# A change to a kernel

A Trainium2 kernel in Tile for eight cores. Each change is traced through the code before it is run; then its result is given, and at the end why.

## The reference

~~~python
import numpy as np
import jax
import jax.numpy as jnp
def _softmax(x, axis=-1):
    return jax.nn.softmax(x, axis=axis)
def _gelu(x):
    return jax.nn.gelu(x, approximate=True)
def _silu(x):
    return jax.nn.silu(x)
def _sigmoid(x):
    return jax.nn.sigmoid(x)
def _layernorm(x, axis=-1, eps=1e-05):
    m = jnp.mean(x, axis=axis, keepdims=True)
    v = jnp.var(x, axis=axis, keepdims=True)
    return (x - m) / jnp.sqrt(v + eps)
def _scatter_add(tgt, idx, src, axis=0):
    return tgt.at[idx].add(src)
def _segment_sum(src, seg, n):
    return jax.ops.segment_sum(src, seg, n)
kernel_name = 'mk_seq_preln_d1_jaxref_r8_34f60e'
def setup_float32(seed: int=0):
    np.random.seed(seed)
    _w = jnp.asarray
    def _L0_attn_setup():
        import jax, jax.numpy as jnp
        import numpy as np
        EPS = 1e-05
        NUM_HEADS = 16
        FEATURE_DIM = 16
        CHUNK = 64
        def _phi(x):
            f = x.shape[-1]
            return (x[..., :, None] * x[..., None, :]).reshape(*x.shape[:-1], f * f)
        key = jax.random.key(0)
        ks = jax.random.split(key, 5)
        b, l, d = (4, 256, 128)
        h, f = (NUM_HEADS, FEATURE_DIM)
        hd = d // h
        scale = 0.02
        return {'hidden_states': jax.random.normal(ks[0], (b, l, d), jnp.float32), 'Wq': jax.random.normal(ks[1], (d, h * f), jnp.float32) * scale, 'Wk': jax.random.normal(ks[2], (d, h * f), jnp.float32) * scale, 'Wv': jax.random.normal(ks[3], (d, h * hd), jnp.float32) * scale, 'Wo': jax.random.normal(ks[4], (h * hd, d), jnp.float32) * scale}
    _L0_attn_in = _L0_attn_setup()
    def _L0_ffn_setup():
        import jax, jax.numpy as jnp
        import numpy as np
        B, S, D, E, K = (4, 256, 128, 8, 2)
        H = 4 * D
        key = jax.random.key(0)
        ks = jax.random.split(key, 4)
        sc = lambda n: 1.0 / np.sqrt(n)
        return {'x': jax.random.normal(ks[0], (B, S, D), jnp.float32), 'gate_w': jax.random.normal(ks[1], (D, E), jnp.float32) * sc(D), 'gate_b': jnp.zeros((E,), jnp.float32), 'w1': jax.random.normal(ks[2], (E, D, H), jnp.float32) * sc(D), 'b1': jnp.zeros((E, H), jnp.float32), 'w2': jax.random.normal(ks[3], (E, H, D), jnp.float32) * sc(H), 'b2': jnp.zeros((E, D), jnp.float32)}
    _L0_ffn_in = _L0_ffn_setup()
    _d = {'L0_attn_hidden_states': _L0_attn_in['hidden_states'], 'L0_attn_Wq': _L0_attn_in['Wq'], 'L0_attn_Wk': _L0_attn_in['Wk'], 'L0_attn_Wv': _L0_attn_in['Wv'], 'L0_attn_Wo': _L0_attn_in['Wo'], 'L0_ffn_gate_w': _L0_ffn_in['gate_w'], 'L0_ffn_gate_b': _L0_ffn_in['gate_b'], 'L0_ffn_w1': _L0_ffn_in['w1'], 'L0_ffn_b1': _L0_ffn_in['b1'], 'L0_ffn_w2': _L0_ffn_in['w2'], 'L0_ffn_b2': _L0_ffn_in['b2']}
    _x0 = _d['L0_attn_hidden_states']
    _d['L0_attn_hidden_states'] = jax.random.normal(jax.random.fold_in(jax.random.key(0), 1), (16, 256, 128), dtype=_x0.dtype)
    del _x0
    return _d
def reference_float32(L0_attn_hidden_states, L0_attn_Wq, L0_attn_Wk, L0_attn_Wv, L0_attn_Wo, L0_ffn_gate_w, L0_ffn_gate_b, L0_ffn_w1, L0_ffn_b1, L0_ffn_w2, L0_ffn_b2):
    def _L0_attn_ref(hidden_states, Wq, Wk, Wv, Wo):
        import jax, jax.numpy as jnp
        import numpy as np
        EPS = 1e-05
        NUM_HEADS = 16
        FEATURE_DIM = 16
        CHUNK = 64
        def _phi(x):
            f = x.shape[-1]
            return (x[..., :, None] * x[..., None, :]).reshape(*x.shape[:-1], f * f)
        b, l, d = hidden_states.shape
        h, f = (NUM_HEADS, FEATURE_DIM)
        hd = d // h
        q = (hidden_states @ Wq).reshape(b, l, h, f).transpose(0, 2, 1, 3)
        k = (hidden_states @ Wk).reshape(b, l, h, f).transpose(0, 2, 1, 3)
        v = (hidden_states @ Wv).reshape(b, l, h, hd).transpose(0, 2, 1, 3)
        q = q * f ** (-0.5)
        n = l // CHUNK
        qc = q.reshape(b, h, n, CHUNK, f)
        kc = k.reshape(b, h, n, CHUNK, f)
        vc = v.reshape(b, h, n, CHUNK, hd)
        phi_q = _phi(qc)
        phi_k = _phi(kc)
        mask = jnp.tril(jnp.ones((CHUNK, CHUNK), dtype=q.dtype))
        def step(carry, inp):
            S, z = carry
            pq, pk, qi, ki, vi = inp
            inter_o = jnp.einsum('bhcf,bhfd->bhcd', pq, S)
            inter_z = jnp.einsum('bhcf,bhf->bhc', pq, z)
            A = jnp.einsum('bhcf,bhsf->bhcs', qi, ki) ** 2 * mask
            intra_o = jnp.einsum('bhcs,bhsd->bhcd', A, vi)
            intra_z = A.sum(-1)
            o = (inter_o + intra_o) / (inter_z + intra_z + EPS)[..., None]
            S = S + jnp.einsum('bhcf,bhcd->bhfd', pk, vi)
            z = z + pk.sum(2)
            return ((S, z), o)
        f2 = f * f
        S0 = jnp.zeros((b, h, f2, hd), q.dtype)
        z0 = jnp.zeros((b, h, f2), q.dtype)
        xs = (jnp.moveaxis(phi_q, 2, 0), jnp.moveaxis(phi_k, 2, 0), jnp.moveaxis(qc, 2, 0), jnp.moveaxis(kc, 2, 0), jnp.moveaxis(vc, 2, 0))
        _, o = jax.lax.scan(step, (S0, z0), xs)
        o = jnp.moveaxis(o, 0, 2).reshape(b, h, l, hd)
        o = o.transpose(0, 2, 1, 3).reshape(b, l, h * hd)
        return o @ Wo
    def _L0_ffn_ref(x, gate_w, gate_b, w1, b1, w2, b2):
        import jax, jax.numpy as jnp
        import numpy as np
        B, S, D, E, K = (4, 256, 128, 8, 2)
        H = 4 * D
        Bx, Sx, Dx = x.shape
        n_exp = w1.shape[0]
        logits = jnp.einsum('bsd,de->bse', x, gate_w) + gate_b
        scores = jax.nn.softmax(logits, axis=-1)
        topk_s, topk_i = jax.lax.top_k(scores, K)
        onehot = jax.nn.one_hot(topk_i, n_exp, dtype=scores.dtype)
        dispatch = jnp.einsum('bske,bsk->bse', onehot, topk_s)
        xf = x.reshape(-1, Dx)
        wf = dispatch.reshape(-1, n_exp)
        out = jnp.zeros_like(xf)
        for i in range(n_exp):
            wi = wf[:, i:i + 1]
            h = jax.nn.relu(xf * wi @ w1[i] + b1[i])
            y = h @ w2[i] + b2[i]
            out = jnp.where(wi > 0, y, out)
        return out.reshape(Bx, Sx, Dx)
    x = L0_attn_hidden_states
    x = x + _L0_attn_ref(_layernorm(x, axis=-1), L0_attn_Wq, L0_attn_Wk, L0_attn_Wv, L0_attn_Wo)
    x = x + _L0_ffn_ref(_layernorm(x, axis=-1), L0_ffn_gate_w, L0_ffn_gate_b, L0_ffn_w1, L0_ffn_b1, L0_ffn_w2, L0_ffn_b2)
    return x
_drawn_inputs = setup_float32
def setup_float32(seed=0):
    import zlib
    import numpy as np
    out = dict(_drawn_inputs(seed))
    spreads = {'L0_ffn_gate_b': (0.0, 0.1), 'L0_ffn_b1': (0.0, 0.1), 'L0_ffn_b2': (0.0, 0.1)}
    factors = {}
    for name, (base, spread) in spreads.items():
        noise = np.random.default_rng([zlib.crc32(name.encode()), seed]).standard_normal(out[name].shape)
        drawn = base * np.exp(spread * noise) if base else spread * noise
        out[name] = jnp.asarray(drawn.astype(out[name].dtype))
    for name, factor in factors.items():
        out[name] = (out[name] * factor).astype(out[name].dtype)
    return out
def setup_inputs():
    return {k: jnp.asarray(v).astype(jnp.bfloat16) for k, v in setup_float32(0).items()}
def reference(**inputs):
    out = reference_float32(**{k: v.astype(jnp.float32) for k, v in inputs.items()})
    return jax.tree.map(lambda v: v.astype(jnp.bfloat16), out)
~~~

## The kernel

This version passes the check below. Lines that stand in the diff are not repeated here, as marked.

~~~python
import concourse.bass as bass
import concourse.tile as tile
from concourse import mybir
# ... lines 4 to 12 stand in the diff
    nc = tc.nc
    x = ins["L0_attn_hidden_states"]
    Wq, Wk, Wv, Wo = (ins["L0_attn_" + n] for n in ("Wq", "Wk", "Wv", "Wo"))
    gw, gb = ins["L0_ffn_gate_w"], ins["L0_ffn_gate_b"]
    w1, b1, w2, b2 = (ins["L0_ffn_" + n] for n in ("w1", "b1", "w2", "b2"))
    out = outs[0]
# ... lines 19 to 60 stand in the diff
            sl = mask[64 * hh : 64 * hh + 64, :]
# ... lines 62 to 110 stand in the diff
            for j in range(2):
                nc.vector.bn_stats(out=st[:, j, :], in_=src[:, j, :])
                nc.vector.bn_aggr(out=mv[:, j, :], in_=st[:, j, :])
            lg = wp.tile([128, 2], F32, name=name + "lg")
            rs = wp.tile([128, 2], F32, name=name + "rs")
# ... lines 116 to 126 stand in the diff
                nc.vector.tensor_scalar(
# ... lines 128 to 154 stand in the diff
                    nc.tensor.matmul(
# ... lines 156 to 162 stand in the diff
                    dst, lhsT=kbd[r, T, i].rearrange("r par t -> r (par t)"), rhs=qT[r, T, 64 * i : 256],
                    start=True, stop=True, tile_position=(32 * s, 0),
                )
            def square(dst, src, on_act):
                if on_act:
                    nc.scalar.activation(out=dst, in_=src, func=ACTF.Square)
# ... lines 169 to 190 stand in the diff
                    s = 2 * u + s2
                    for T in range(2):
                        score(T, s, 2, sc[:, s2, 192 * T + 64 : 192 * T + 192])
                        score(T, s, 3, sc[:, s2, 192 * T : 192 * T + 64])
# ... lines 195 to 203 stand in the diff
                for tt, lhs, i in (
                    (0, a1[:, 256:384], 0), (0, a1[:, 0:128], 1), (1, a1[:, 384:512], 0), (1, a1[:, 128:256], 1),
                    (1, a2[:, 128:256], 2), (1, a2[:, 0:128], 3),
                ):
                    nc.tensor.matmul(
# ... lines 209 to 214 stand in the diff
            )
            rec = wp.tile([128, 2, 16], F32, name="rec")
            nc.vector.reciprocal(out=rec[:], in_=den[:])
            o = wp.tile([128, 2, 16, 8], BF, name="o")
            for tt in range(2):
                nc.vector.tensor_tensor(
                    out=o[:, tt].rearrange("p (a c) e -> p a c e", c=2),
                    in0=pav[:, tt, :, 0:16].rearrange("p a (c e) -> p a c e", c=2),
# ... lines 223 to 340 stand in the diff
~~~

## The check

Each version is built for the chip and then run in the instruction-level simulator with its race detector on. The run must end, and the outputs must be finite and agree with the reference within bounds. A version can fail by a data race, a semaphore race, a deadlock, NaN or inf, wrong values, a read of memory that it has not written, or a refusal by the build. The simulator fills memory that was never written with NaN and refuses most reads of bytes that still belong to an earlier tile. Tile gives a tile its slot at its first write; tiles of one tag take their slots in the order in which the code first writes them, while other ready work may be reordered; a deadlock over slots is found when the kernel is built.

## Change 1, to the kernel above

~~~diff
--- before.py
+++ after.py
@@ -4,9 +4,12 @@
 BF = mybir.dt.bfloat16
 F32 = mybir.dt.float32
 U16 = mybir.dt.uint16
+F16 = mybir.dt.float16
+I32 = mybir.dt.int32
 ALU = mybir.AluOpType
 ACTF = mybir.ActivationFunctionType
 AX = mybir.AxisListType
+NS = 258
 def input_shard_spec():
     return {"L0_attn_hidden_states": (("core_a", "core_b", "hbm"), None, None)}
 def kernel(tc, ins, outs):
@@ -19,42 +22,48 @@
     with (
         tc.sbuf_pool(name="const", bufs=1) as cp,
         tc.sbuf_pool(name="work", bufs=2) as wp,
-        tc.sbuf_pool(name="hid", bufs=3) as hp,
-        tc.psum_pool(name="pg", bufs=4) as pg,
+        tc.psum_pool(name="pg", bufs=3) as pg,
+        tc.psum_pool(name="pa", bufs=1) as pa,
         tc.psum_pool(name="ps", bufs=2) as ps,
     ):
         nc.scalar.preload_act_table_set("natural_log_exp_and_others")
         x_sb = [cp.tile([128, 2, 128], BF, name=f"x{b}") for b in range(2)]
-        for b in range(2):
-            nc.sync.dma_start(out=x_sb[b][:], in_=x[b].rearrange("(p j) d -> p j d", j=2))
         wq_sb = cp.tile([128, 256], BF, name="wq")
         wk_sb = cp.tile([128, 256], BF, name="wk")
         wv_sb = cp.tile([128, 128], BF, name="wv")
         wo_sb = cp.tile([128, 136], BF, name="wo")
         gw_sb = cp.tile([128, 8], BF, name="gw")
         gb_sb = cp.tile([128, 8], BF, name="gb")
-        b1_sb = cp.tile([8, 512], BF, name="b1")
-        b2_sb = cp.tile([8, 128], BF, name="b2")
+        b1_sb = cp.tile([128, 512], BF, name="b1")
+        b2_sb = cp.tile([128, 128], BF, name="b2")
         w1_sb = cp.tile([128, 8, 512], BF, name="w1")
         w2_sb = cp.tile([128, 8, 4, 128], BF, name="w2")
+        for b in range(2):
+            nc.sync.dma_start(out=x_sb[b][:], in_=x[b].rearrange("(p j) d -> p j d", j=2))
+        nc.scalar.dma_start(out=wq_sb[:], in_=Wq[:, :])
         nc.scalar.dma_start(out=wk_sb[:], in_=Wk[:, :])
-        nc.scalar.dma_start(out=wq_sb[:], in_=Wq[:, :])
         nc.sync.dma_start(out=wv_sb[:], in_=Wv[:, :])
+        nc.sync.dma_start(out=gw_sb[:], in_=gw[:, :])
         nc.sync.dma_start(out=wo_sb[:, 0:128], in_=Wo[:, :])
-        nc.sync.dma_start(out=gw_sb[:], in_=gw[:, :])
         nc.sync.dma_start(out=gb_sb[:], in_=gb[:].unsqueeze(0).to_broadcast([128, 8]))
-        nc.sync.dma_start(out=b1_sb[:], in_=b1[:, :])
-        nc.sync.dma_start(out=b2_sb[:], in_=b2[:, :])
-        for q in range(2):
-            nc.sync.dma_start(out=w1_sb[:, 4 * q : 4 * q + 4, :], in_=w1[4 * q : 4 * q + 4].rearrange("e d h -> d e h"))
-            nc.sync.dma_start(
-                out=w2_sb[:, 4 * q : 4 * q + 4], in_=w2[4 * q : 4 * q + 4].rearrange("e (p h) d -> p e h d", h=4)
-            )
         ident = cp.tile([128, 128], BF, name="ident")
         nc.gpsimd.memset(ident[:], 0.0)
         nc.gpsimd.affine_select(
             out=ident[:], in_=ident[:], compare_op=ALU.not_equal, fill=1.0, base=0, pattern=[[-1, 128]], channel_multiplier=1
         )
+        eps_t = cp.tile([128, 1], F32, name="eps")
+        nc.gpsimd.memset(eps_t[:], 1e-5)
+        par_t = cp.tile([128, 2], F32, name="par")
+        nc.vector.tensor_reduce(
+            out=par_t[:], in_=ident[:].rearrange("p (g a f) -> p a g f", a=2, f=16), axis=AX.XY, op=ALU.add
+        )
+        nc.vector.tensor_scalar(out=par_t[:], in0=par_t[:], scalar1=0.25, scalar2=None, op0=ALU.mult)
+        vbd = cp.tile([128, 2, 4, 8, 18], BF, name="vbd")
+        nc.gpsimd.memset(vbd[:], 0.0)
+        nc.gpsimd.memset(vbd[0:64, :, :, :, 16], 1.0)
+        nc.gpsimd.memset(vbd[64:128, :, :, :, 17], 1.0)
+        A1 = [cp.tile([128, 8, 512], BF, name=f"A1_{b}") for b in range(2)]
+        A2 = [cp.tile([128, 8, 256], BF, name=f"A2_{b}") for b in range(2)]
         mask = cp.tile([128, 64], BF, name="mask")
         nc.gpsimd.memset(mask[:], 1.0)
         for hh in range(2):
@@ -62,49 +71,52 @@
             nc.gpsimd.affine_select(
                 out=sl, in_=sl, compare_op=ALU.is_ge, fill=0.0, base=0, pattern=[[1, 64]], channel_multiplier=-1
             )
-        neghalf = cp.tile([128, 2], F32, name="neghalf")
-        nc.gpsimd.memset(neghalf[:], -0.5)
-        ones = cp.tile([128, 128], BF, name="ones")
-        nc.gpsimd.memset(ones[:], 1.0)
-        iota = cp.tile([128, 8], F32, name="iota")
-        nc.gpsimd.iota(iota[:], pattern=[[1, 8]], base=0, channel_multiplier=0, allow_small_or_imprecise_dtypes=True)
-        eps_t = cp.tile([128, 1], F32, name="eps")
-        nc.gpsimd.memset(eps_t[:], 1e-5)
-        A1 = [cp.tile([128, 8, 512], BF, name=f"A1_{b}") for b in range(2)]
-        A2 = [cp.tile([128, 8, 256], BF, name=f"A2_{b}") for b in range(2)]
-        vbd = cp.tile([128, 2, 4, 8, 18], BF, name="vbd")
         for b in range(2):
             nc.gpsimd.memset(A1[b][:, :, 0:64], 0.0)
             nc.gpsimd.memset(A2[b][:, :, 0:64], 0.0)
-        nc.gpsimd.memset(vbd[:], 0.0)
-        nc.gpsimd.memset(vbd[0:64, :, :, :, 16], 1.0)
-        nc.gpsimd.memset(vbd[64:128, :, :, :, 17], 1.0)
-        wkm = cp.tile([128, 2, 256], BF, name="wkm")
-        nc.gpsimd.memset(wkm[:], 0.0)
-        wk_v = wk_sb[:].rearrange("d (g par f) -> d g par f", par=2, f=16)
-        for par in range(2):
-            dst = wkm[:, par, :].rearrange("d (g par f) -> d g par f", par=2, f=16)
-            nc.vector.tensor_scalar(
-                out=dst[:, :, par, :], in0=wk_v[:, :, par, :], scalar1=0.25, scalar2=None, op0=ALU.mult
-            )
-        b1T = cp.tile([128, 4, 8], F32, name="b1T")
-        b1v = b1_sb[:].rearrange("e (p h) -> e p h", h=4)
-        tb = pg.tile([128, 4, 8], BF, name="g")
-        for h in range(4):
-            nc.tensor.transpose(tb[:, h, :], b1v[:, :, h], ident[0:8, 0:8])
-        nc.vector.tensor_copy(out=b1T[:], in_=tb[:])
-        tw = pg.tile([128, 128], BF, name="g")
-        nc.tensor.transpose(tw[:], wo_sb[:, 0:128], ident[:])
+        ones = cp.tile([128, 128], BF, name="ones")
+        nones = cp.tile([128, 128], BF, name="nones")
+        ntri = cp.tile([128, 128], BF, name="ntri")
+        iota = cp.tile([128, 8], F32, name="iota")
+        iotas = cp.tile([128, NS], F16, name="iotas")
+        oh = cp.tile([128, 2, 2, 128], BF, name="oh")
+        gc = cp.tile([128, 8], F32, name="gc")
+        gch = cp.tile([128, 8], BF, name="gch")
+        gcl = cp.tile([128, 8], BF, name="gcl")
+        gbf = cp.tile([128, 8], F32, name="gbf")
         woT = cp.tile([128, 128], BF, name="woT")
-        nc.vector.tensor_copy(out=woT[:], in_=tw[:])
-        tg = pg.tile([128, 16], F32, name="g")
-        nc.tensor.matmul(tg[:, 0:8], lhsT=woT[:], rhs=gw_sb[:], start=True, stop=True)
-        nc.tensor.matmul(tg[:, 8:16], lhsT=ones[:], rhs=gw_sb[:], start=True, stop=True)
-        nc.vector.tensor_copy(out=wo_sb[:, 128:136], in_=tg[:, 0:8])
-        gsum = cp.tile([128, 8], F32, name="gsum")
-        nc.vector.tensor_copy(out=gsum[:], in_=tg[:, 8:16])
-        gbf = cp.tile([128, 8], F32, name="gbf")
-        nc.vector.tensor_copy(out=gbf[:], in_=gb_sb[:])
+        def late_consts():
+            nc.gpsimd.memset(b1_sb[:], 0.0)
+            nc.gpsimd.memset(b2_sb[:], 0.0)
+            nc.sync.dma_start(out=b1_sb[0:8, :], in_=b1[:, :])
+            nc.sync.dma_start(out=b2_sb[0:8, :], in_=b2[:, :])
+            for q in range(2):
+                es = slice(4 * q, 4 * q + 4)
+                nc.sync.dma_start(out=w1_sb[:, es, :], in_=w1[es].rearrange("e d h -> d e h"))
+                nc.sync.dma_start(out=w2_sb[:, es], in_=w2[es].rearrange("e (p h) d -> p e h d", h=4))
+            nc.gpsimd.memset(ones[:], 1.0)
+            nc.gpsimd.memset(nones[:], -1.0)
+            nc.gpsimd.affine_select(
+                out=ntri[:], in_=nones[:], compare_op=ALU.is_ge, fill=0.0, base=0, pattern=[[-1, 128]], channel_multiplier=1
+            )
+            nc.gpsimd.iota(iota[:], pattern=[[1, 8]], base=0, channel_multiplier=0, allow_small_or_imprecise_dtypes=True)
+            nc.gpsimd.iota(iotas[:], pattern=[[1, NS]], base=-1, channel_multiplier=0, allow_small_or_imprecise_dtypes=True)
+            nc.gpsimd.memset(oh[:], 0.0)
+        def gate_consts():
+            tg = pg.tile([128, 8], F32, name="g")
+            nc.tensor.matmul(tg[:], lhsT=ones[:], rhs=gw_sb[:], start=True, stop=True)
+            nc.vector.scalar_tensor_tensor(
+                out=gc[:], in0=tg[:], scalar=-1.0 / 128, in1=gw_sb[:], op0=ALU.mult, op1=ALU.add
+            )
+            nc.vector.tensor_copy(out=gch[:], in_=gc[:])
+            nc.vector.tensor_tensor(out=gcl[:], in0=gc[:], in1=gch[:], op=ALU.subtract)
+            tw = pg.tile([128, 128], BF, name="g")
+            nc.tensor.transpose(tw[:], wo_sb[:, 0:128], ident[:])
+            nc.vector.tensor_copy(out=woT[:], in_=tw[:])
+            tg2 = pg.tile([128, 8], F32, name="g")
+            nc.tensor.matmul(tg2[:], lhsT=woT[:], rhs=gch[:], start=True, stop=True)
+            nc.vector.tensor_copy(out=wo_sb[:, 128:136], in_=tg2[:])
+            nc.gpsimd.tensor_copy(out=gbf[:], in_=gb_sb[:])
         def stats(src, name):
             st = wp.tile([128, 2, 6], F32, name=name + "st")
             mv = wp.tile([128, 2, 2], F32, name=name + "mv")
@@ -116,11 +128,10 @@
             nc.scalar.activation(out=lg[:], in_=mv[:, :, 1], func=ACTF.Ln, bias=eps_t[:], scale=1.0)
             nc.scalar.activation(out=rs[:], in_=lg[:], func=ACTF.Exp, bias=0.0, scale=-0.5)
             return mv, rs
-        xsT = cp.tile([128, 2, 2, 128], BF, name="xsT")
-        msk = cp.tile([128, 2, 2, 8], U16, name="msk")
-        oh = cp.tile([128, 2, 2, 8], BF, name="oh")
         x2 = cp.tile([128, 2, 2, 128], F32, name="x2")
-        for b in range(2):
+        S = [{}, {}]
+        def stage_qkv(b):
+            st = S[b]
             mv, rs = stats(x_sb[b], "l1")
             xn = wp.tile([128, 2, 128], BF, name="xn")
             for j in range(2):
@@ -128,27 +139,31 @@
                     out=xn[:, j, :], in0=x_sb[b][:, j, :], scalar1=mv[:, j, 0:1], scalar2=rs[:, j : j + 1],
                     op0=ALU.subtract, op1=ALU.mult,
                 )
+            yield
             tp = pg.tile([128, 4, 128], BF, name="g")
             for j in range(2):
                 nc.tensor.transpose(tp[:, j, :], xn[:, j, :], ident[:])
+            for j in range(2):
                 nc.tensor.transpose(tp[:, 2 + j, :], x_sb[b][:, j, :], ident[:])
             xnT = wp.tile([128, 256], BF, name="xnT")
             nc.vector.tensor_copy(out=xnT[:].rearrange("d (p j) -> d j p", j=2), in_=tp[:, 0:2, :])
-            xrT = wp.tile([128, 2, 128], BF, name="xrT")
+            xrT = st["xrT"] = wp.tile([128, 2, 128], BF, name="xrT")
             nc.scalar.copy(out=xrT[:], in_=tp[:, 2:4, :])
-            qT = wp.tile([128, 2, 256], BF, name="qT")
+            yield
+            qT = st["qT"] = wp.tile([128, 2, 256], BF, name="qT")
             pq = pg.tile([128, 2, 256], F32, name="g")
             for T in range(2):
                 nc.tensor.matmul(pq[:, T, :], lhsT=wq_sb[:, 128 * T : 128 * T + 128], rhs=xnT[:], start=True, stop=True)
-            nc.vector.tensor_copy(out=qT[:], in_=pq[:])
-            kbd = wp.tile([128, 2, 4, 2, 64], BF, name="kbd")
-            for par in range(2):
-                pk = pg.tile([128, 2, 4, 64], F32, name="g")
-                for T in range(2):
-                    nc.tensor.matmul(
-                        pk[:, T], lhsT=wkm[:, par, 128 * T : 128 * T + 128], rhs=xnT[:], start=True, stop=True
-                    )
-                nc.scalar.copy(out=kbd[:, :, :, par, :], in_=pk[:])
+            nc.scalar.copy(out=qT[:], in_=pq[:])
+            kbd = st["kbd"] = wp.tile([128, 2, 4, 2, 64], BF, name="kbd")
+            pk = pg.tile([128, 2, 4, 64], F32, name="g")
+            for T in range(2):
+                nc.tensor.matmul(pk[:, T], lhsT=wk_sb[:, 128 * T : 128 * T + 128], rhs=xnT[:], start=True, stop=True)
+            nc.vector.tensor_scalar(
+                out=kbd[:, :, :, 0, :], in0=pk[:], scalar1=par_t[:, 0:1], scalar2=None, op0=ALU.mult
+            )
+            nc.scalar.activation(out=kbd[:, :, :, 1, :], in_=pk[:], func=ACTF.Copy, scale=par_t[:, 1:2])
+            yield
             pv = pg.tile([128, 4, 8, 2, 8], F32, name="g")
             for i in range(4):
                 for hh in range(2):
@@ -156,7 +171,10 @@
                         pv[64 * hh : 64 * hh + 64, i], lhsT=xnT[:, 64 * i : 64 * i + 64], rhs=wv_sb[:], start=True, stop=True,
                     )
             nc.vector.tensor_copy(out=vbd[0:64, b, :, :, 0:8], in_=pv[0:64, :, :, 0, :])
-            nc.scalar.copy(out=vbd[64:128, b, :, :, 8:16], in_=pv[64:128, :, :, 1, :])
+            nc.vector.tensor_copy(out=vbd[64:128, b, :, :, 8:16], in_=pv[64:128, :, :, 1, :])
+            yield
+        def stage_scores(b):
+            qT, kbd = S[b]["qT"], S[b]["kbd"]
             def score(T, s, i, dst):
                 r = slice(32 * s, 32 * s + 32)
                 nc.tensor.matmul(
@@ -169,22 +187,11 @@
                 else:
                     nc.vector.tensor_copy(out=dst, in_=src)
                     nc.vector.tensor_tensor(out=dst, in0=dst, in1=dst, op=ALU.mult)
-            def domask(ap):
+            def domask(ap, eng):
                 n = ap.shape[1:]
-                eng = nc.gpsimd
                 eng.tensor_tensor(
                     out=ap, in0=ap, in1=mask[:].unsqueeze(1).unsqueeze(1).to_broadcast([128, n[0], n[1], 64]), op=ALU.mult
                 )
-            for T in range(2):
-                for u in range(2):
-                    sc = ps.tile([128, 2, 512], F32, name="sc")
-                    for s2 in range(2):
-                        s = 2 * u + s2
-                        score(T, s, 0, sc[:, s2, 192:448])
-                        score(T, s, 1, sc[:, s2, 0:192])
-                    pr = slice(4 * T + 2 * u, 4 * T + 2 * u + 2)
-                    square(A1[b][:, pr, 64:512], sc[:, :, 0:448], on_act=not (u == 1 and T == 1))
-                    domask(A1[b][:, pr, 64:448].rearrange("p s (k c) -> p s k c", c=192)[:, :, :, 0:64])
             for u in range(2):
                 sc = ps.tile([128, 2, 512], F32, name="sc")
                 for s2 in range(2):
@@ -195,9 +202,27 @@
                 dst = A2[b][:].rearrange("p (T s) c -> p s T c", s=4)[:, 2 * u : 2 * u + 2, :, 64:256]
                 src = sc[:, :, 0:384].rearrange("p s (T c) -> p s T c", c=192)
                 for T in range(2):
-                    square(dst[:, :, T, :], src[:, :, T, :], on_act=(u == 0))
-                    domask(dst[:, :, T, 0:128].rearrange("p s (k c) -> p s k c", c=64))
-            pav = pg.tile([128, 2, 8, 18], F32, name="g")
+                    square(dst[:, :, T, :], src[:, :, T, :], on_act=not (u == 1 and b == 0))
+                for T in range(2):
+                    domask(dst[:, :, T, 0:128].rearrange("p s (k c) -> p s k c", c=64), nc.gpsimd if u == 0 else nc.vector)
+                yield
+            for T in range(2):
+                for u in range(2):
+                    sc = ps.tile([128, 2, 512], F32, name="sc")
+                    for s2 in range(2):
+                        s = 2 * u + s2
+                        score(T, s, 0, sc[:, s2, 192:448])
+                        score(T, s, 1, sc[:, s2, 0:192])
+                    pr = slice(4 * T + 2 * u, 4 * T + 2 * u + 2)
+                    square(A1[b][:, pr, 64:512], sc[:, :, 0:448], on_act=not (T == 0 and u == 1 and b == 0))
+                    domask(
+                        A1[b][:, pr, 64:448].rearrange("p s (k c) -> p s k c", c=192)[:, :, :, 0:64],
+                        nc.gpsimd if (T == 0 and u == 0) else nc.vector,
+                    )
+                    yield
+        def stage_post(b):
+            st = S[b]
+            pav = pa.tile([128, 2, 8, 18], F32, name="av")
             first = True
             for p8 in range(8):
                 a1, a2 = A1[b][:, p8, :], A2[b][:, p8, :]
@@ -209,6 +234,8 @@
                         pav[:, tt, p8, :], lhsT=lhs, rhs=vbd[:, b, i, p8, :], start=first, stop=True, skip_group_check=True
                     )
                     first = False
+                if p8 % 2 == 1 and p8 < 7:
+                    yield
             den = wp.tile([128, 2, 16], F32, name="den")
             nc.vector.tensor_scalar(
                 out=den[:].rearrange("p t (a c) -> p t a c", c=2), in0=pav[:, :, :, 16:18], scalar1=1e-5, scalar2=None, op0=ALU.add
@@ -223,118 +250,182 @@
                     in1=rec[:, tt, :].rearrange("p (a c) -> p a c", c=2).unsqueeze(3).to_broadcast([128, 8, 2, 8]),
                     op=ALU.mult,
                 )
+            yield
             po = pg.tile([128, 2, 128], BF, name="g")
             for tt in range(2):
                 nc.tensor.transpose(po[:, tt, :], o[:, tt].rearrange("p a e -> p (a e)"), ident[:])
             oT = wp.tile([128, 256], BF, name="oT")
             nc.vector.tensor_copy(out=oT[:].rearrange("d (t p) -> d t p", t=2), in_=po[:])
+            yield
             oTv = oT[:].rearrange("d (p j) -> d p j", j=2)
             pw = pg.tile([128, 2, 136], F32, name="g")
+            xrT = st["xrT"]
             for j in range(2):
                 nc.tensor.matmul(pw[:, j, :], lhsT=oTv[:, :, j], rhs=wo_sb[:], start=True, stop=False, skip_group_check=True)
-                nc.tensor.matmul(pw[:, j, 128:136], lhsT=xrT[:, j, :], rhs=gw_sb[:], start=False, stop=True, skip_group_check=True)
+                nc.tensor.matmul(pw[:, j, 128:136], lhsT=xrT[:, j, :], rhs=gch[:], start=False, stop=True, skip_group_check=True)
+                nc.tensor.matmul(pw[:, j, 128:136], lhsT=xrT[:, j, :], rhs=gcl[:], start=False, stop=True, skip_group_check=True)
             nc.vector.tensor_tensor(out=x2[:, b], in0=pw[:, :, 0:128], in1=x_sb[b][:], op=ALU.add)
             mv2, rs2 = stats(x2[:, b], "l2")
+            yield
             lg = wp.tile([128, 2, 8], F32, name="lgt")
             m8 = wp.tile([128, 2, 8], F32, name="m8")
             i8 = wp.tile([128, 2, 8], U16, name="i8")
-            nm = wp.tile([128, 2], F32, name="nm")
-            nc.vector.tensor_scalar(out=nm[:], in0=mv2[:, :, 0], scalar1=-1.0, scalar2=None, op0=ALU.mult)
             for j in range(2):
                 nc.vector.scalar_tensor_tensor(
-                    out=lg[:, j, :], in0=gsum[:], scalar=nm[:, j : j + 1], in1=pw[:, j, 128:136], op0=ALU.mult, op1=ALU.add
-                )
-                nc.vector.scalar_tensor_tensor(
-                    out=lg[:, j, :], in0=lg[:, j, :], scalar=rs2[:, j : j + 1], in1=gbf[:], op0=ALU.mult, op1=ALU.add
+                    out=lg[:, j, :], in0=pw[:, j, 128:136], scalar=rs2[:, j : j + 1], in1=gbf[:], op0=ALU.mult, op1=ALU.add
                 )
                 nc.vector.max_with_indices(m8[:, j, :], i8[:, j, :], lg[:, j, :])
+            yield
             ex = wp.tile([128, 2, 8], F32, name="ex")
             nc.vector.tensor_tensor(
                 out=ex[:], in0=m8[:], in1=m8[:, :, 0:1].to_broadcast([128, 2, 8]), op=ALU.subtract
             )
             nc.scalar.activation(out=ex[:], in_=ex[:], func=ACTF.Exp)
+            i2 = wp.tile([128, 2, 2], F32, name="i2")
+            nc.vector.tensor_copy(out=i2[:], in_=i8[:, :, 0:2])
+            idx = wp.tile([128, 2], F32, name="idx")
+            nc.vector.scalar_tensor_tensor(
+                out=idx[:], in0=ex[:, :, 1], scalar=0.0, in1=i2[:, :, 1], op0=ALU.is_gt, op1=ALU.mult
+            )
+            nc.vector.tensor_tensor(out=idx[:], in0=idx[:], in1=i2[:, :, 0], op=ALU.max)
+            idb = idx[:].unsqueeze(2).to_broadcast([128, 2, 8])
+            iob = iota[:].unsqueeze(1).to_broadcast([128, 2, 8])
+            le = wp.tile([128, 2, 8], BF, name="le")
+            nc.vector.tensor_tensor(out=le[:], in0=iob, in1=idb, op=ALU.is_ge)
+            ohb = oh[:, b, :, 0:8]
+            nc.vector.tensor_tensor(out=ohb, in0=iob, in1=idb, op=ALU.is_equal)
+            pp = pg.tile([128, 3, 8], F32, name="g")
+            for k, (mats) in enumerate((((ntri, 0), (nones, 1)), ((ntri, 1),), ())):
+                nc.tensor.matmul(pp[:, k, :], lhsT=ones[:], rhs=le[:, 0, :], start=(k == 0), stop=False, skip_group_check=True)
+                nc.tensor.matmul(pp[:, k, :], lhsT=ones[:], rhs=le[:, 1, :], start=False, stop=True, skip_group_check=True)
+                for m, j in mats:
+                    nc.tensor.matmul(pp[:, k, :], lhsT=m[:], rhs=ohb[:, j, :], start=False, stop=True, skip_group_check=True)
+            yield
             sm = wp.tile([128, 2], F32, name="sm")
             nc.vector.tensor_reduce(out=sm[:], in_=ex[:], axis=AX.X, op=ALU.add)
             nc.vector.reciprocal(out=sm[:], in_=sm[:])
-            i2 = wp.tile([128, 2, 2], F32, name="i2")
-            nc.vector.tensor_copy(out=i2[:], in_=i8[:, :, 0:2])
-            sv = wp.tile([128, 2, 2], F32, name="sv")
-            nc.vector.tensor_tensor(out=sv[:], in0=ex[:, :, 0:2], in1=sm[:].unsqueeze(2).to_broadcast([128, 2, 2]), op=ALU.mult)
+            nc.vector.tensor_tensor(out=sm[:], in0=sm[:], in1=rs2[:], op=ALU.mult)
             c = wp.tile([128, 2], F32, name="c")
-            nc.vector.tensor_tensor(out=c[:], in0=i2[:, :, 1], in1=i2[:, :, 0], op=ALU.is_gt)
-            nc.vector.scalar_tensor_tensor(out=c[:], in0=sv[:, :, 1], scalar=0.0, in1=c[:], op0=ALU.is_gt, op1=ALU.mult)
-            dd = wp.tile([128, 2, 2], F32, name="dd")
-            nc.vector.tensor_tensor(out=dd[:, :, 0], in0=sv[:, :, 1], in1=sv[:, :, 0], op=ALU.subtract)
-            nc.vector.tensor_tensor(out=dd[:, :, 1], in0=i2[:, :, 1], in1=i2[:, :, 0], op=ALU.subtract)
-            nc.vector.tensor_tensor(out=dd[:], in0=dd[:], in1=c[:].unsqueeze(2).to_broadcast([128, 2, 2]), op=ALU.mult)
-            nc.vector.tensor_tensor(out=dd[:, :, 0], in0=dd[:, :, 0], in1=sv[:, :, 0], op=ALU.add)
-            nc.vector.tensor_tensor(out=dd[:, :, 1], in0=dd[:, :, 1], in1=i2[:, :, 0], op=ALU.add)
+            nc.vector.tensor_tensor(out=c[:], in0=idx[:], in1=i2[:, :, 0], op=ALU.is_gt)
+            nc.vector.scalar_tensor_tensor(out=c[:], in0=ex[:, :, 1], scalar=-1.0, in1=c[:], op0=ALU.add, op1=ALU.mult)
             wsc = wp.tile([128, 2], F32, name="wsc")
-            nc.vector.tensor_tensor(out=wsc[:], in0=dd[:, :, 0], in1=rs2[:], op=ALU.mult)
+            nc.vector.scalar_tensor_tensor(out=wsc[:], in0=c[:], scalar=1.0, in1=sm[:], op0=ALU.add, op1=ALU.mult)
+            tmp = wp.tile([128, 2, 8], F32, name="tmp")
+            nc.vector.tensor_tensor(out=tmp[:], in0=pp[:, 0:2, :], in1=ohb, op=ALU.mult)
+            pos = wp.tile([128, 2], F32, name="pos")
+            nc.vector.tensor_reduce(out=pos[:], in_=tmp[:], axis=AX.X, op=ALU.add)
+            cnt = wp.tile([1, 8], I32, name="cnt")
+            nc.vector.tensor_scalar(out=cnt[:, 0:4], in0=pp[0:1, 2, 0:4], scalar1=1.0, scalar2=None, op0=ALU.add)
+            nc.vector.tensor_scalar(
+                out=cnt[:, 4:8], in0=pp[0:1, 2, 3:7], scalar1=-1.0, scalar2=float(NS - 1), op0=ALU.mult, op1=ALU.add
+            )
+            P = st["P"] = wp.tile([128, 2, NS], BF, name="P")
             xs = wp.tile([128, 2, 128], BF, name="xs")
             for j in range(2):
                 nc.vector.tensor_scalar(
                     out=xs[:, j, :], in0=x2[:, b, j, :], scalar1=mv2[:, j, 0:1], scalar2=wsc[:, j : j + 1],
                     op0=ALU.subtract, op1=ALU.mult,
                 )
-                nc.vector.tensor_scalar(
-                    out=msk[:, b, j, :], in0=iota[:], scalar1=dd[:, j, 1:2], scalar2=None, op0=ALU.is_equal
-                )
-                nc.vector.tensor_scalar(
-                    out=oh[:, b, j, :], in0=iota[:], scalar1=dd[:, j, 1:2], scalar2=None, op0=ALU.is_equal
-                )
-            pt = pg.tile([128, 2, 128], BF, name="g")
-            for j in range(2):
-                nc.tensor.transpose(pt[:, j, :], xs[:, j, :], ident[:])
-            nc.vector.tensor_copy(out=xsT[:, b], in_=pt[:])
-            pot = pg.tile([8, 2, 128], BF, name="g")
-            for j in range(2):
-                nc.tensor.transpose(pot[:, j, :], oh[:, b, j, :], ident[:])
-            ohT = wp.tile([8, 2, 128], BF, name="ohT")
-            nc.vector.tensor_copy(out=ohT[:], in_=pot[:])
-            pb = pg.tile([128, 2, 128], F32, name="g")
-            for j in range(2):
-                nc.tensor.matmul(pb[:, j, :], lhsT=ohT[:, j, :], rhs=b2_sb[:], start=True, stop=True)
-            nc.vector.tensor_tensor(out=x2[:, b], in0=pb[:], in1=x2[:, b], op=ALU.add)
-        acc = cp.tile([128, 4, 128], F32, name="acc")
-        nc.gpsimd.memset(acc[:], 0.0)
-        rhs = xsT[:].rearrange("d b j p -> d (b j p)")
-        for e in range(8):
-            hT = hp.tile([128, 4, 512], BF, name="hT")
-            for h in range(4):
-                ph = pg.tile([128, 512], F32, name="g")
-                lhs = w1_sb[:, e, :].rearrange("d (p h) -> d p h", h=4)[:, :, h]
-                nc.tensor.matmul(ph[:], lhsT=lhs, rhs=rhs, start=True, stop=True)
-                if h % 2 == 0:
-                    nc.scalar.activation(out=hT[:, h, :], in_=ph[:], func=ACTF.Relu, bias=b1T[:, h, e : e + 1])
+                nc.vector.tensor_scalar(out=P[:, j, :], in0=iotas[:], scalar1=pos[:, j : j + 1], scalar2=None, op0=ALU.is_equal)
+            yield
+            px = pg.tile([128, NS], F32, name="g")
+            for j in range(2):
+                nc.tensor.matmul(px[:], lhsT=xs[:, j, :], rhs=P[:, j, :], start=(j == 0), stop=(j == 1))
+            pho = pg.tile([128, NS], F32, name="g")
+            for j in range(2):
+                nc.tensor.matmul(pho[:], lhsT=oh[:, b, j, :], rhs=P[:, j, :], start=(j == 0), stop=(j == 1))
+            xsT = st["xsT"] = wp.tile([128, NS], BF, name="xsT")
+            nc.vector.tensor_copy(out=xsT[:], in_=px[:])
+            ohT = st["ohT"] = wp.tile([128, NS], BF, name="ohT")
+            nc.scalar.copy(out=ohT[:], in_=pho[:])
+            st["cnt"] = cnt
+            yield
+        def stage_ffn(b):
+            st = S[b]
+            xsT, ohT, cnt, P = st["xsT"], st["ohT"], st["cnt"], st["P"]
+            _, vals = nc.values_load_multi_w_load_instructions(
+                cnt[0:1, 0:8], engines=[mybir.EngineType.PE], min_val=1, max_val=NS - 1,
+                skip_runtime_bounds_check_because="token counts plus one",
+            )
+            srs = [nc.tensor.shape_register(8 * b + e) for e in range(8)]
+            nc.tensor.move_shape(srs[0:4], [[(1, v)] for v in vals[0:4]])
+            nc.tensor.move_shape(srs[4:8], [[(-1, v)] for v in vals[4:8]])
+            def cols(ap, e):
+                return (ap[:, 0:NS] if e < 4 else ap[:, NS - 1 :: -1]).shape_from_register(srs[e])
+            order = (3, 2, 1, 0, 4, 5, 6, 7)
+            hT = wp.tile([128, 4, NS], BF, name="hT")
+            w1v = w1_sb[:].rearrange("d e (p h) -> d e p h", h=4)
+            b1v = b1_sb[:].rearrange("d (p h) -> d p h", h=4)
+            for u in range(2):
+                ph = ps.tile([128, 2, 512], F32, name="sc")
+                for hh in range(2):
+                    h = 2 * u + hh
+                    for e in order:
+                        nc.tensor.matmul(
+                            cols(ph[:, hh, 0:NS], e), lhsT=w1v[:, e, :, h], rhs=cols(xsT[:], e),
+                            start=True, stop=True, skip_group_check=True,
+                        )
+                    nc.tensor.matmul(
+                        ph[:, hh, 0:NS], lhsT=b1v[:, :, h], rhs=ohT[:], start=False, stop=True, skip_group_check=True
+                    )
+                if u == 0:
+                    nc.scalar.activation(out=hT[:, 0:2, :], in_=ph[:, :, 0:NS], func=ACTF.Relu)
                 else:
-                    nc.vector.tensor_scalar(
-                        out=hT[:, h, :], in0=ph[:], scalar1=b1T[:, h, e : e + 1], scalar2=0.0, op0=ALU.add, op1=ALU.max
-                    )
-            py = ps.tile([128, 4, 128], F32, name="sc")
-            for jj in range(4):
+                    nc.vector.tensor_scalar(out=hT[:, 2:4, :], in0=ph[:, :, 0:NS], scalar1=0.0, scalar2=None, op0=ALU.max)
+                yield
+            pt = pg.tile([128, 2, 2, 128], BF, name="g")
+            for cc in range(2):
+                for j in range(2):
+                    nc.tensor.transpose(pt[:, cc, j, :], P[:, j, 1 + 128 * cc : 129 + 128 * cc], ident[:])
+            PT = wp.tile([128, 2, 2, 128], BF, name="PT")
+            nc.scalar.copy(out=PT[:], in_=pt[:])
+            py = pg.tile([128, NS], F32, name="g")
+            for e in order:
                 for h in range(4):
                     nc.tensor.matmul(
-                        py[:, jj, :], lhsT=hT[:, h, 128 * jj : 128 * jj + 128], rhs=w2_sb[:, e, h, :],
-                        start=(h == 0), stop=(h == 3),
+                        cols(py[:], e), lhsT=w2_sb[:, e, h, :], rhs=cols(hT[:, h, :], e),
+                        start=(h == 0), stop=True, skip_group_check=True,
                     )
-            nc.vector.copy_predicated(
-                out=acc[:],
-                mask=msk[:].rearrange("p b j e -> p (b j) e")[:, :, e : e + 1].to_broadcast([128, 4, 128]),
-                data=py[:],
-            )
-        mine = cp.tile([128, 2, 256], BF, name="mine")
-        nc.vector.tensor_tensor(
-            out=mine[:].rearrange("p b (j d) -> p (b j) d", j=2), in0=acc[:], in1=x2[:].rearrange("p b j d -> p (b j) d"), op=ALU.add
-        )
-        every = cp.tile([128, 8, 512], BF, name="every")
-        with tc.collective(replica_groups=[list(range(8))], shared_outs=[every[:]], sems=1) as cc:
-            (recv,) = cc.sems
-            cc.remote_dma_broadcast_einops(
-                every[:], mine[:].rearrange("p b f -> p (b f)"), remote_sem=recv, repeat="R p f -> S p R f"
-            )
-            cc.wait_inc(recv, 16, acquire=[every[:]])
-        nc.sync.dma_start(
-            out=out.rearrange("(r b) (p j) d -> p (r b) (j d)", b=2, j=2),
-            in_=every[:].rearrange("p r (b f) -> p (r b) f", b=2),
-        )
+            nc.tensor.matmul(py[:], lhsT=b2_sb[:], rhs=ohT[:], start=False, stop=True, skip_group_check=True)
+            yT = wp.tile([128, 256], BF, name="yT")
+            nc.vector.tensor_copy(out=yT[:], in_=py[:, 1:257])
+            yield
+            pz = pg.tile([128, 2, 128], BF, name="g")
+            for cc in range(2):
+                nc.tensor.transpose(pz[:, cc, :], yT[:, 128 * cc : 128 * cc + 128], ident[:])
+            y = wp.tile([128, 2, 128], BF, name="y")
+            nc.vector.tensor_copy(out=y[:], in_=pz[:])
+            po = pg.tile([128, 2, 128], F32, name="g")
+            for j in range(2):
+                for cc in range(2):
+                    nc.tensor.matmul(po[:, j, :], lhsT=PT[:, cc, j, :], rhs=y[:, cc, :], start=(cc == 0), stop=(cc == 1))
+            mine = st["mine"] = cp.tile([128, 256], BF, name=f"mine{b}")
+            nc.vector.tensor_tensor(
+                out=mine[:].rearrange("p (j d) -> p j d", j=2), in0=po[:], in1=x2[:, b], op=ALU.add
+            )
+            yield
+        def gather(b):
+            every = cp.tile([128, 8, 256], BF, name=f"every{b}")
+            with tc.collective(replica_groups=[list(range(8))], shared_outs=[every[:]], sems=1) as cc:
+                (recv,) = cc.sems
+                cc.remote_dma_broadcast_einops(every[:], S[b]["mine"][:], remote_sem=recv, repeat="R p f -> S p R f")
+                cc.wait_inc(recv, 16, acquire=[every[:]])
+            nc.sync.dma_start(
+                out=out.rearrange("(r b) (p j) d -> b p r (j d)", b=2, j=2)[b], in_=every[:]
+            )
+        def run(*gens):
+            gens = list(gens)
+            while gens:
+                for g in list(gens):
+                    if next(g, "end") == "end":
+                        gens.remove(g)
+        run(stage_qkv(0))
+        late_consts()
+        run(stage_scores(0))
+        run(stage_qkv(1))
+        gate_consts()
+        run(stage_post(0), stage_scores(1))
+        run(stage_ffn(0), stage_post(1))
+        gather(0)
+        run(stage_ffn(1))
+        gather(1)
~~~

### Trace

1. The diff, hunk by hunk.
 - Header: adds F16, I32 and `NS = 258`.
 - Pools: `hid` goes, `pg` falls from 4 to 3, `pa` (1) is new, `ps` stays at 2. `b1_sb` and `b2_sb` grow to 128 rows. `par_t` is new, and the `vbd`, `A1`, `A2` setup moves.
 - Constants: `wkm`, `b1T`, `gsum`, `neghalf` go. `late_consts` and `gate_consts` fill `ones`, `nones`, `ntri`, `iotas`, `oh`, `gch`, `gcl`, `woT`, `gbf` and `wo_sb[:, 128:136]`.
 - `stage_qkv`, `stage_scores`, `stage_post`: generators. K is masked by `par_t`, `pav` moves to `pa`, and the gate uses centred weights.
 - Routing: `le`, `oh`, `pp`, `pos`, `cnt`, `P`, `px`, `pho` sort tokens by expert.
 - `stage_ffn`: shape registers, `ph`, `py`, `pz`, `po`, `mine`.
 - `gather` runs twice, and `run` interleaves generators.

2. PSUM space. `pg` takes 3 banks and `pa` one. A `ps` tile `[128, 2, 512]` F32 is 4096 bytes, two banks, and two of them make 4. The total is 8 of 8. `px`, `pho` and `py` hold 258 × 4 = 1032 bytes, inside one bank. `ph[:, hh, 0:NS]` starts at a bank boundary for each `hh`. It fits exactly.

3. Can three `pg` slots deadlock under the interleaving? In `stage_post(1)`, `pw` lives over one yield until `lg` reads it, `pp` over one, and `px`, `pho` die within their step. `stage_ffn(0)` makes `pt`, `py`, then `pz`, `po`, each pair consumed around its own step, and it ends after four steps. Post's first four steps use `pa` and reach their `pg` tiles at step five. A fourth tile always waits on reads written earlier in the code. `gate_consts` uses `tg`, `tw`, `tg2` and reads each at once. No cycle appears.

4. Are the new constants written before their reads? `late_consts()` runs before `gate_consts()`, so `ones` precedes `tg`; `nones` is set before the `affine_select` into `ntri`. `b1_sb` and `b2_sb` are zeroed over 128 rows, then rows 0 to 7 are loaded; Tile orders these overlapping writes. `oh` is zeroed and then columns 0:8 are filled per `b`. `gch` and `woT` precede `tg2`, and `wo_sb[:, 128:136]` precedes `pw`. GpSimd touches SBUF only: `gbf` is copied from `gb_sb`. Each read has its writer.

5. K masking. `ident` viewed as `p a g f` and summed over XY gives 1 where the partition's 16-row group has parity `a`; times 0.25 this is the former `wkm` scale. `kbd[:, :, :, 0, :]` and `[..., 1, :]` are both filled. `vbd[64:128]` merely moves to VectorE with the same shape. The values agree with the reference scale of 16 ** -0.5.

6. The gate. Is the mean removed correctly? `gc = gw - sum/128`, so any constant across `d` drops out, and `rs2` then scales. For `x`, `gch` plus `gcl` restores precision. In `pw`, the `start=True` for `j = 1` clears the bank's bits, but the `j = 0` group has had all three matmuls by then. The sums stand.

7. The sort. `ntri[p, i]` is -1 for p >= i. For `k = 0` the sum is C_e minus the remaining tokens of expert e, including all of `j = 1`; `k = 1` subtracts only its own remainder. Ranks run over [C_{e-1}, C_e). `iotas` starts at -1, so rank 0 matches column 1 and rank 255 matches column 256; columns 0 and 257 stay zero. In `pp` only `k = 0` starts, and it clears the bank, so later groups find clear bits on disjoint columns, overwrite first and then add. Sound.

8. Register counts. `cnt[e] = C_e + 1` for e below 4 gives the prefix 0..C_e. `cnt[4:8] = 257 - C_{e-1}` counts backward from column 257 down to C_{e-1} + 1. Minimum 1, maximum 257 = `NS - 1`. Order 3, 2, 1, 0 overwrites ever shorter prefixes; 4, 5, 6, 7 ever shorter suffixes. Prefix 3 and suffix 4 meet without a hole, so all 258 columns hold data. How the builder treats a register-shaped reversed operand is not shown.

9. What do the written bits look like when the bias is added? The lines are `start=True, stop=True` for each `e`, then
 `ph[:, hh, 0:NS], lhsT=b1v[:, :, h], rhs=ohT[:], start=False`.
 The Trainium skill's PSUM page says that a first matmul clears the bits of the whole 2 KiB bank on the quadrants it writes, whatever columns it covers, and keeps the data. First trip, `u = 0, hh = 0`: with C_e = 32(e+1), expert 3 writes columns 0..128 and sets those bits. Expert 2 clears all and sets 0..96. Expert 0 leaves only 0..32 set. Expert 4 clears those and sets 129..257. Last, expert 7 clears everything and sets 225..257. The data of columns 0..224 is still there, but its bits are clear.

10. The bias matmul then covers 0..257 without a start. Per the same page it adds where the bit is set and overwrites where it is clear. Columns 225..257 become product plus bias; columns 0..224 become `b1` alone. Could the simulator clear just the written columns? The passing code's `pav` starts once, `start=first`, for all its columns, in `pg` slots earlier matmuls such as `pq` used; it relies on the bank-wide clear. The question ends in a fault: for tokens of experts 0 to 6, `hT` is relu(b1).

11. The same in `py`: each expert's `h == 0` matmul starts and clears the bank; `h = 1..3` add correctly within its columns. After expert 7 only its suffix has bits set, and `lhsT=b2_sb[:]` with `start=False` overwrites the rest by `b2`. So all tokens but those of expert 7 receive `x2 + b2`, finite, with the expert product lost. Both `b` stages do this on all cores, whatever the schedule. Program order on TensorE makes expert 7 the last start.

12. Remaining places. `mine` is one tile per `b`, and each `gather` has its own `every`, its own `recv` and a wait of 16 before the output DMA. The outputs for `b = 0` and `b = 1` are disjoint rows. `PT` and `pz` transposes are BF in, BF out, with an even count of 128. None adds a fault.

13. Weighing. The lost products in `ph` and `py` are certain and finite, and the FFN term is too large beside `x` to hide within bounds. A refusal over the register-shaped reversed access stays possible but is not shown. The expectation is a run that ends with wrong numbers.

Verdict before the run: it gives wrong values (chance of passing: 12 in 100).

### Result

The version gave wrong values.

~~~text
AssertionError: relative error 1.984817e-01 > 2e-2
assert 0.19848173498429503 < 0.02
~~~

## Trying a fix

Steps 9 to 11 found it: the relative error 1.984817e-01 against 2e-2 fits the products lost in `ph` and `py`. A repair must add each bias before the next expert's start clears its bits; overlapping prefixes and suffixes still need those starts.

~~~diff
--- before.py
+++ after.py
@@ -366,7 +366,8 @@
                             start=True, stop=True, skip_group_check=True,
                         )
-                    nc.tensor.matmul(
-                        ph[:, hh, 0:NS], lhsT=b1v[:, :, h], rhs=ohT[:], start=False, stop=True, skip_group_check=True
-                    )
+                        nc.tensor.matmul(
+                            cols(ph[:, hh, 0:NS], e), lhsT=b1v[:, :, h], rhs=cols(ohT[:], e),
+                            start=False, stop=True, skip_group_check=True,
+                        )
                 if u == 0:
                     nc.scalar.activation(out=hT[:, 0:2, :], in_=ph[:, :, 0:NS], func=ACTF.Relu)
@@ -387,5 +388,7 @@
                         start=(h == 0), stop=True, skip_group_check=True,
                     )
-            nc.tensor.matmul(py[:], lhsT=b2_sb[:], rhs=ohT[:], start=False, stop=True, skip_group_check=True)
+                nc.tensor.matmul(
+                    cols(py[:], e), lhsT=b2_sb[:], rhs=cols(ohT[:], e), start=False, stop=True, skip_group_check=True
+                )
             yT = wp.tile([128, 256], BF, name="yT")
             nc.vector.tensor_copy(out=yT[:], in_=py[:, 1:257])
~~~

Each bias matmul covers exactly the columns whose bits its expert's start has just set, so it adds. Later starts clear bits but keep the data, and later experts overwrite only columns that they or their successors own. `ohT` picks each column's bias. No tile or bank is added. The risk is 14 more register-shaped matmuls per output row block, or a numerical fault in routing that the lost products hid. Both seem small. Chance of passing: 88 in 100.

The patched version passed the check.

The patch cures the fault: each bias adds to set bits, and the two edits were tested only together. The patched version was not run on a chip. It gives up one full-width bias matmul per bank. The forecast's "14 more register-shaped matmuls per output row block" is false: each block has 7 more matmuls (8 register-shaped for 1 full-width), 35 per `b`. The forecast's "must" is too strong: a bias could also be added outside the accumulation, as it was before the change.

## Why change 1 failed

The deciding rule is the Trainium skill's PSUM page: a start clears the written bits of its whole 2 KiB bank on the quadrants written and keeps the data, and a matmul without a start overwrites where the bit is clear. Before the change `b1T` was added when `ph` was read out, and `b2` had its own tile `pb`, so neither bias was a matmul that had to add onto columns whose bits a later start had cleared. A chip would be harmed too: the page gives the bank-wide clear as measured on trn2.

The trace in hindsight. The verdict was right. Steps 9 to 11 decided it, and they hold: with C_e = 32(e+1), expert 7's suffix is columns 225 to 257. The 8 banks of step 2 and the column ranges of step 8 agree on a recount.

The runs settle step 8's doubt: the register-shaped reversed operands built and ran, and in the patched version `ohT` is read that way too. Step 3's deadlock question is settled as well, since the build found none. The pass bears out steps 9 to 11 and leaves no fault in the routing, the gate or the gathers that this check can see.

To carry over. When a matmul with `start=False` is to add onto columns of a PSUM bank in which more than one `start=True` matmul runs, check which columns still have their written bit after the last start in that bank and quadrant.
